# A change to a kernel

A Trainium2 kernel in Tile for eight cores. Each change is traced through the code before it is run; then its result is given, and at the end why.

## The inputs

From the reference program:

~~~python
kernel_name = 'mk_macaron_d1_jaxref_r8_faab82'
_drawn_inputs = setup_float32
def setup_float32(seed: int=0):
    np.random.seed(seed)
    _w = jnp.asarray
    def _L0_attn_setup():
        import jax, jax.numpy as jnp
        import numpy as np
        B, S, D = (2, 256, 256)
        H, HD = (16, 128)
        NEG_INF = -1e+30
        def _rope_tables(seq_len, head_dim):
            freqs = 1.0 / 10000.0 ** (np.arange(0, head_dim, 2, dtype=np.float32) / head_dim)
            pos = np.arange(seq_len, dtype=np.float32)
            ang = np.outer(pos, freqs)
            return (jnp.asarray(np.cos(ang)), jnp.asarray(np.sin(ang)))
        def _apply_rope(x, cos, sin):
            x1 = x[..., 0::2]
            x2 = x[..., 1::2]
            rx1 = x1 * cos - x2 * sin
            rx2 = x1 * sin + x2 * cos
            return jnp.stack([rx1, rx2], axis=-1).reshape(x.shape)
        key = jax.random.key(0)
        ks = jax.random.split(key, 5)
        scale = 1.0 / np.sqrt(D)
        return {'x': jax.random.normal(ks[0], (B, S, D), dtype=jnp.float32), 'Wq': jax.random.normal(ks[1], (D, H * HD), dtype=jnp.float32) * scale, 'Wk': jax.random.normal(ks[2], (D, H * HD), dtype=jnp.float32) * scale, 'Wv': jax.random.normal(ks[3], (D, H * HD), dtype=jnp.float32) * scale, 'Wo': jax.random.normal(ks[4], (H * HD, D), dtype=jnp.float32) * scale}
    _L0_attn_in = _L0_attn_setup()
    def _L0_ffn_setup():
        import jax, jax.numpy as jnp
        import numpy as np
        NUM_EXPERTS = 4
        key = jax.random.key(0)
        k1, k2, k3 = jax.random.split(key, 3)
        B, N, H = (8, 256, 256)
        E = NUM_EXPERTS
        I = H * 4 // E
        x = jax.random.normal(k1, (B, N, H), dtype=jnp.float32)
        gate_up_proj = jax.random.normal(k2, (E, H, 2 * I), dtype=jnp.float32) * 0.02
        down_proj = jax.random.normal(k3, (E, I, H), dtype=jnp.float32) * 0.02
        return {'x': x, 'gate_up_proj': gate_up_proj, 'down_proj': down_proj}
    _L0_ffn_in = _L0_ffn_setup()
    _d = {'L0_attn_x': _L0_attn_in['x'], 'L0_attn_Wq': _L0_attn_in['Wq'], 'L0_attn_Wk': _L0_attn_in['Wk'], 'L0_attn_Wv': _L0_attn_in['Wv'], 'L0_attn_Wo': _L0_attn_in['Wo'], 'L0_ffn_gate_up_proj': _L0_ffn_in['gate_up_proj'], 'L0_ffn_down_proj': _L0_ffn_in['down_proj']}
    _x0 = _d['L0_attn_x']
    _d['L0_attn_x'] = jax.random.normal(jax.random.fold_in(jax.random.key(0), 1), (4, 1024, 256), dtype=_x0.dtype)
    del _x0
    return _d
def setup_float32(seed=0):
    import zlib
    import numpy as np
    out = dict(_drawn_inputs(seed))
    spreads = {}
    factors = {'L0_ffn_gate_up_proj': 3.498, 'L0_ffn_down_proj': 3.497}
    for name, (base, spread) in spreads.items():
        noise = np.random.default_rng([zlib.crc32(name.encode()), seed]).standard_normal(out[name].shape)
        drawn = base * np.exp(spread * noise) if base else spread * noise
        out[name] = jnp.asarray(drawn.astype(out[name].dtype))
    for name, factor in factors.items():
        out[name] = (out[name] * factor).astype(out[name].dtype)
    return out
def setup_inputs():
    return {k: jnp.asarray(v).astype(jnp.bfloat16) for k, v in setup_float32(0).items()}
~~~

## The kernel

This version passes the check below.

~~~python
import contextlib
import numpy as np
import ml_dtypes
import concourse.bass as bass
from concourse import mybir
from concourse.replica_groups import get_cc_xor_peer_info
BF = mybir.dt.bfloat16
F32 = mybir.dt.float32
I32 = mybir.dt.int32
AF = mybir.ActivationFunctionType
OP = mybir.AluOpType
ET = mybir.EngineType
P = 128
S = 1024
D = 256
NH = 8
SCALE = 1.0 / np.sqrt(128.0)
EPS = 1e-5
GRAM = 2.0 ** -7
LIMIT = 78.0
def input_shard_spec():
    return {}
def _tables():
    freqs = 1.0 / 10000.0 ** (np.arange(0, P, 2, dtype=np.float32) / P)
    ang = np.outer(np.arange(S, dtype=np.float32), freqs)
    cos, sin = np.cos(ang).T, np.sin(ang).T
    c = np.repeat(cos, 2, axis=0)
    s = np.repeat(sin, 2, axis=0)
    s[0::2] *= -1.0
    return np.concatenate([c, s], axis=1).astype(ml_dtypes.bfloat16)
def _recompute(tc, ins, out, tab_d, id_d):
    nc = tc.nc
    x, wq, wk, wv, wo = (ins["L0_attn_" + n] for n in ("x", "Wq", "Wk", "Wv", "Wo"))
    gup, dnp = ins["L0_ffn_gate_up_proj"], ins["L0_ffn_down_proj"]
    with (
        tc.tile_pool(name="fc", bufs=1) as fc,
        tc.tile_pool(name="fw", bufs=2) as fw,
        tc.tile_pool(name="fs", bufs=2, space=bass.MemoryType.PSUM) as fs,
        tc.tile_pool(name="fm", bufs=2, space=bass.MemoryType.PSUM) as fm,
        tc.tile_pool(name="ft", bufs=2, space=bass.MemoryType.PSUM) as ft,
    ):
        def wide(shape):
            return fs.tile(shape, F32, name="fs", tag="fs")
        def mid(shape):
            return fm.tile(shape, F32, name="fm", tag="fm")
        ident = fc.tile([P, P], BF, name="f_ident")
        nc.gpsimd.dma_start(out=ident[:], in_=id_d[:, :])
        tab = fc.tile([P, 2, S], BF, name="f_tab")
        nc.gpsimd.dma_start(out=tab[:], in_=tab_d[:, :].rearrange("p (c s) -> p c s", c=2))
        gu = fc.tile([P, 4, 2, 512], BF, name="f_gu")
        dn = fc.tile([P, 4, 2, D], BF, name="f_dn")
        for e in range(4):
            nc.gpsimd.dma_start(out=gu[:, e], in_=gup[e, :, :].rearrange("(k p) f -> p k f", p=P))
            nc.gpsimd.dma_start(out=dn[:, e], in_=dnp[e, :, :].rearrange("(k p) f -> p k f", p=P))
        nhalf = fc.tile([P, 1], F32, name="f_nhalf")
        nc.gpsimd.memset(nhalf[:], -0.5)
        xs = fc.tile([P, 8, D], BF, name="f_xs")
        x1 = fc.tile([P, 8, D], F32, name="f_x1")
        ys = fc.tile([P, 8, D], BF, name="f_ys")
        h2T = fc.tile([P, 2, S], BF, name="f_h2T")
        qT = fc.tile([P, S], BF, name="f_qT")
        kT = fc.tile([P, S], BF, name="f_kT")
        v_sb = fc.tile([P, 8, P], BF, name="f_v")
        ctxT = fc.tile([P, S], BF, name="f_ctxT")
        mask = fc.tile([P, 8, S], BF, name="f_mask")
        nc.gpsimd.memset(mask[:], 0.0)
        for i in range(8):
            nc.gpsimd.affine_select(out=mask[:, i, :], in_=mask[:, i, :], pattern=[[-1, S]], compare_op=OP.is_ge, fill=-1e30, base=i * P, channel_multiplier=1)
        def norm_flip(src):
            st = fw.tile([P, 6], F32, name="f_st")
            mv = fw.tile([P, 2], F32, name="f_mv")
            nc.vector.bn_stats(out=st[:], in_=src)
            nc.vector.bn_aggr(out=mv[:], in_=st[:])
            rs = fw.tile([P, 1], F32, name="f_rs")
            nc.vector.tensor_scalar(out=rs[:], in0=mv[:, 1:2], scalar1=EPS, scalar2=None, op0=OP.add)
            nc.gpsimd.tensor_tensor(out=rs[:], in0=rs[:], in1=nhalf[:], op=OP.pow)
            h = fw.tile([P, D], BF, name="f_h")
            nc.vector.tensor_scalar(out=h[:], in0=src, scalar1=mv[:, 0:1], scalar2=rs[:], op0=OP.subtract, op1=OP.mult)
            ps = ft.tile([P, 2, P], BF, name="ft", tag="ft")
            for k in range(2):
                nc.tensor.transpose(out=ps[:, k, :], in_=h[:, k * P:(k + 1) * P], identity=ident[:])
            return ps
        def at(t, i):
            return t[:, bass.ds(i, 1), :].rearrange("p a d -> p (a d)")
        def ffn(src, dst):
            with tc.For_i(0, 4) as e:
                hT = fw.tile([P, 2, 256], BF, name="f_hT")
                for f in range(2):
                    nc.scalar.copy(out=hT[:, :, f * P:(f + 1) * P], in_=norm_flip(at(src, 2 * e + f))[:])
                g_ps = wide([P, 4, 256])
                for c in range(4):
                    for k in range(2):
                        nc.tensor.matmul(g_ps[:, c, :], lhsT=at(gu[:, :, k, c * P:(c + 1) * P], e), rhs=hT[:, k, :], start=(k == 0), stop=(k == 1))
                th = fw.tile([P, 2, 256], F32, name="f_th")
                nc.scalar.activation(th[:], g_ps[:, 0:2], AF.Tanh, scale=0.5)
                nc.vector.scalar_tensor_tensor(out=th[:], in0=th[:], scalar=1.0, in1=g_ps[:, 0:2], op0=OP.add, op1=OP.mult)
                it = fw.tile([P, 2, 256], BF, name="f_it")
                nc.vector.tensor_tensor(out=it[:], in0=g_ps[:, 2:4], in1=th[:], op=OP.mult)
                for f in range(2):
                    d_ps = mid([P, D])
                    for c in range(2):
                        nc.tensor.matmul(d_ps[:], lhsT=it[:, c, f * P:(f + 1) * P], rhs=at(dn[:, :, c, :], e), start=(c == 0), stop=(c == 1))
                    nc.vector.scalar_tensor_tensor(out=at(dst, 2 * e + f), in0=d_ps[:], scalar=0.25, in1=at(src, 2 * e + f), op0=OP.mult, op1=OP.add)
        with tc.For_i(0, 4) as b:
            xv = x[bass.ds(b, 1), :, :].rearrange("b (f p e) d -> e p (b f) d", f=2, e=4)
            ov = out[bass.ds(b, 1), :, :].rearrange("b (f p e) d -> e p (b f) d", f=2, e=4)
            for e in range(4):
                nc.gpsimd.dma_start(out=xs[:, 2 * e:2 * e + 2, :], in_=xv[e])
            ffn(xs, x1)
            hv = h2T[:].rearrange("p k (f q e) -> p k e f q", f=2, e=4)
            with tc.For_i(0, 4) as e:
                for f in range(2):
                    nc.vector.tensor_copy(out=hv[:, :, bass.ds(e, 1), f, :].rearrange("p k e q -> p k (e q)"), in_=norm_flip(at(x1, 2 * e + f))[:])
            with tc.For_i(0, 2048, P) as c0:
                wh = fw.tile([P, 3, 2, P], BF, name="f_wh")
                for n, w in enumerate((wq, wk, wv)):
                    nc.gpsimd.dma_start(out=wh[:, n], in_=w[:, bass.ds(c0, P)].rearrange("(k p) f -> p k f", p=P))
                woh = fw.tile([P, D], BF, name="f_woh")
                nc.gpsimd.dma_start(out=woh[:], in_=wo[bass.ds(c0, P), :])
                for n, dst in enumerate((qT, kT)):
                    qb = fw.tile([P, S], BF, name="f_qb")
                    for t in range(2):
                        ps = mid([P, 512])
                        for k in range(2):
                            nc.tensor.matmul(ps[:], lhsT=wh[:, n, k, :], rhs=h2T[:, k, t * 512:(t + 1) * 512], start=(k == 0), stop=(k == 1))
                        nc.scalar.copy(out=qb[:, t * 512:(t + 1) * 512], in_=ps[:])
                    qs = fw.tile([P, S], BF, name="f_qs")
                    a = qb[:].rearrange("(i two) f -> i two f", two=2)
                    s = qs[:].rearrange("(i two) f -> i two f", two=2)
                    nc.gpsimd.dma_start(out=s[:, 0], in_=a[:, 1])
                    nc.gpsimd.dma_start(out=s[:, 1], in_=a[:, 0])
                    nc.vector.tensor_tensor(out=qb[:], in0=qb[:], in1=tab[:, 0, :], op=OP.mult)
                    nc.vector.tensor_tensor(out=qs[:], in0=qs[:], in1=tab[:, 1, :], op=OP.mult)
                    nc.vector.tensor_tensor(out=dst[:], in0=qb[:], in1=qs[:], op=OP.add)
                for j in range(8):
                    ps = mid([P, P])
                    for k in range(2):
                        nc.tensor.matmul(ps[:], lhsT=h2T[:, k, j * P:(j + 1) * P], rhs=wh[:, 2, k, :], start=(k == 0), stop=(k == 1))
                    nc.scalar.copy(out=v_sb[:, j, :], in_=ps[:])
                with tc.For_i(0, 8) as i:
                    ps = wide([P, S])
                    for a in range(0, S, 512):
                        nc.tensor.matmul(ps[:, a:a + 512], lhsT=qT[:, bass.ds(i * P, P)], rhs=kT[:, a:a + 512], start=True, stop=True)
                    sc = fw.tile([P, S], F32, name="f_sc")
                    nc.vector.scalar_tensor_tensor(out=sc[:], in0=ps[:], scalar=float(SCALE), in1=at(mask, i), op0=OP.mult, op1=OP.add)
                    m = fw.tile([P, 1], F32, name="f_m")
                    nc.vector.reduce_max(out=m[:], in_=sc[:], axis=mybir.AxisListType.X)
                    nc.vector.tensor_scalar(out=m[:], in0=m[:], scalar1=-1.0, scalar2=None, op0=OP.mult)
                    pe = fw.tile([P, S], BF, name="f_pe")
                    l = fw.tile([P, 1], F32, name="f_l")
                    nc.scalar.activation(pe[:], sc[:], AF.Exp, bias=m[:], accum_out=l[:])
                    nc.vector.reciprocal(out=l[:], in_=l[:])
                    pT = fw.tile([P, 8, P], BF, name="f_pT")
                    for j in range(8):
                        tp = ft.tile([P, P], BF, name="ft", tag="ft")
                        nc.tensor.transpose(out=tp[:], in_=pe[:, j * P:(j + 1) * P], identity=ident[:])
                        nc.vector.tensor_copy(out=pT[:, j, :], in_=tp[:])
                    cps = mid([P, P])
                    for j in range(8):
                        nc.tensor.matmul(cps[:], lhsT=pT[:, j, :], rhs=v_sb[:, j, :], start=(j == 0), stop=(j == 7))
                    cx = fw.tile([P, P], BF, name="f_cx")
                    nc.vector.tensor_scalar(out=cx[:], in0=cps[:], scalar1=l[:], scalar2=None, op0=OP.mult)
                    tp = ft.tile([P, P], BF, name="ft", tag="ft")
                    nc.tensor.transpose(out=tp[:], in_=cx[:], identity=ident[:])
                    nc.scalar.copy(out=ctxT[:, bass.ds(i * P, P)], in_=tp[:])
                cv = ctxT[:].rearrange("p (f q e) -> p e f q", f=2, e=4)
                for e in range(4):
                    for f in range(2):
                        ps = mid([P, D])
                        nc.tensor.matmul(ps[:], lhsT=cv[:, e, f, :], rhs=woh[:], start=True, stop=True)
                        nc.vector.tensor_tensor(out=x1[:, 2 * e + f, :], in0=x1[:, 2 * e + f, :], in1=ps[:], op=OP.add)
            ffn(x1, ys)
            for e in range(4):
                nc.gpsimd.dma_start(out=ov[e], in_=ys[:, 2 * e:2 * e + 2, :])
def kernel(tc, ins, outs):
    nc = tc.nc
    out = outs[0]
    tab_d = nc.inline_tensor(_tables(), name="rope_tab")
    id_d = nc.inline_tensor(np.eye(P).astype(ml_dtypes.bfloat16), name="ident_tab")
    with tc.tile_pool(name="outer", bufs=1) as op_:
        flag = op_.tile([1, 1], I32, name="flag")
        _fast(tc, ins, out, tab_d, id_d, flag)
        bad = nc.values_load(flag[0:1, 0:1], min_val=0, max_val=1 << 17, skip_runtime_bounds_check_because="only compared with zero")
        with tc.If(bad > 0, preferred_fallthrough_block=False):
            _recompute(tc, ins, out, tab_d, id_d)
def _fast(tc, ins, out, tab_d, id_d, flag):
    nc = tc.nc
    x, wq, wk, wv, wo = (ins["L0_attn_" + n] for n in ("x", "Wq", "Wk", "Wv", "Wo"))
    gup, dnp = ins["L0_ffn_gate_up_proj"], ins["L0_ffn_down_proj"]
    with (
        tc.tile_pool(name="const", bufs=1) as cp,
        tc.tile_pool(name="work", bufs=2) as wp,
        tc.tile_pool(name="ptp", bufs=3) as ptp,
        tc.tile_pool(name="sps", bufs=2, space=bass.MemoryType.PSUM) as sp_,
        tc.tile_pool(name="mps", bufs=2, space=bass.MemoryType.PSUM) as mp_,
        tc.tile_pool(name="small", bufs=2, space=bass.MemoryType.PSUM) as smallp,
    ):
        def s_ps(shape, dtype=F32):
            return sp_.tile(shape, dtype, name="s", tag="s")
        def m_ps(shape, dtype=F32):
            return mp_.tile(shape, dtype, name="m", tag="m")
        def small(shape, dtype=F32):
            return smallp.tile(shape, dtype, name="small", tag="small")
        pid = nc.sync.partition_id()
        bidx = pid // 2
        par = pid % 2
        x_sb = cp.tile([P, 4, D], BF, name="x_sb")
        xb = x[bass.ds(bidx, 1), :, :].rearrange("b (k q e r) d -> e r q (b k) d", k=4, e=2, r=2)
        def xload(k0, k1):
            for e in range(2):
                nc.sync.dma_start(out=x_sb[e * 64:(e + 1) * 64, k0:k1, :], in_=xb[e, bass.ds(par, 1), :, k0:k1, :].rearrange("r q k d -> (r q) k d"))
        apid = nc.scalar.partition_id()
        apar = nc.scalar.snap(apid % 2)
        nc.scalar.dma_start(
            out=x_sb[64:128, 0:1, :],
            in_=x[bass.ds(apid // 2, 1), :, :].rearrange("b (k q e r) d -> e r q (b k) d", k=4, e=2, r=2)[1, bass.ds(apar, 1), :, 0:1, :].rearrange("r q k d -> (r q) k d"),
        )
        nc.sync.dma_start(out=x_sb[0:64, 0:1, :], in_=xb[0, bass.ds(par, 1), :, 0:1, :].rearrange("r q k d -> (r q) k d"))
        xload(1, 4)
        ident = cp.tile([P, P], BF, name="ident")
        nc.scalar.dma_start(out=ident[:], in_=id_d[:, :])
        gu2 = cp.tile([P, 2, 2, 512], BF, name="gu2")
        for e in range(2):
            nc.sync.dma_start(out=gu2[:, e], in_=gup[bass.ds(par + 2 * e, 1), :, :].rearrange("e (k p) f -> p (e k) f", p=P))
        dn2 = cp.tile([P, 2, 2, D], BF, name="dn2")
        for e in range(2):
            nc.sync.dma_start(out=dn2[:, e], in_=dnp[bass.ds(par + 2 * e, 1), :, :].rearrange("e (k p) f -> p (e k) f", p=P))
        wg = cp.tile([P, 2, 2, 256], BF, name="wg")
        for i, w in enumerate((wq, wk)):
            nc.sync.dma_start(out=wg[:, i], in_=w[:, bass.ds(pid * 256, 256)].rearrange("(k p) f -> p k f", p=P))
        wq_sb = cp.tile([P, 2, 1024], BF, name="wq_sb")
        wk_sb = cp.tile([P, 2, 1024], BF, name="wk_sb")
        wv_sb = cp.tile([P, 2, 1024], BF, name="wv_sb")
        for w_sb, w in ((wv_sb, wv), (wq_sb, wq), (wk_sb, wk)):
            nc.sync.dma_start(out=w_sb[:], in_=w[:, bass.ds(par * 1024, 1024)].rearrange("(k p) f -> p k f", p=P))
        tab = cp.tile([P, 2, S], BF, name="tab")
        nc.sync.dma_start(out=tab[:], in_=tab_d[:, :].rearrange("p (c s) -> p c s", c=2))
        wo_sb = cp.tile([P, NH, D], BF, name="wo_sb")
        vpar = nc.vector.partition_id() % 2
        v_own = nc.vector.snap(vpar)
        v_peer = nc.vector.snap(1 - vpar)
        early = cp.tile([P, 2], F32, name="early")
        nc.vector.memset(early[:, bass.ds(v_own, 1)], 0.0)
        nc.vector.memset(early[:, bass.ds(v_peer, 1)], 0.0)
        nhalf = cp.tile([P, 4], F32, name="nhalf")
        nc.gpsimd.memset(nhalf[:], -0.5)
        zero = cp.tile([P, 512], BF, name="zero")
        nc.vector.memset(zero[:], 0.0)
        warm = cp.tile([P, 4], F32, name="warm")
        nc.scalar.activation(warm[:], nhalf[:], AF.Silu)
        x1 = cp.tile([P, 4, D], F32, name="x1")
        hx = cp.tile([P, 4, D], BF, name="hx")
        hr = cp.tile([P, 4, D], BF, name="hr")
        h2T = [cp.tile([P, 2, 256], BF, name="h2T%d" % b) for b in range(4)]
        qT = cp.tile([P, NH, S], BF, name="qT")
        kT = cp.tile([P, NH, S], BF, name="kT")
        v_sb = cp.tile([P, 8, NH, 130], BF, name="v_sb")
        nc.gpsimd.memset(v_sb[:, :, :, 128:129], 1.0)
        ctxT = cp.tile([P, NH, S], BF, name="ctxT")
        rl = cp.tile([P, NH, 8], F32, name="rl")
        rbuf = cp.tile([P, 4, D], BF, name="rbuf")
        wsb = cp.tile([P, 4, D], BF, name="wsb")
        ybuf = cp.tile([P, 4, D], BF, name="ybuf")
        gbuf = cp.tile([P, 4, 8, D], BF, name="gbuf")
        nc.vector.memset(flag[:], 0)
        ones = cp.tile([P, P], BF, name="ones")
        peak = cp.tile([P, 8, 4], F32, name="peak")
        fscale = cp.tile([P, 1], F32, name="fscale")
        safe = cp.tile([P, 1], F32, name="safe")
        root32 = cp.tile([P, 4], F32, name="root32")
        nc.gpsimd.memset(root32[:], 1.0 / 32)
        tabg = cp.tile([P, 2, S], BF, name="tabg")
        nc.gpsimd.memset(ones[:], 1.0)
        def stats(src, n):
            st = wp.tile([P, n, 6], F32, name="st", tag="st%d" % n, bufs=4)
            mv = wp.tile([P, n, 2], F32, name="mv", tag="mv%d" % n, bufs=4)
            for k in range(n):
                nc.vector.bn_stats(out=st[:, k, :], in_=src[:, k, :])
            for k in range(n):
                nc.vector.bn_aggr(out=mv[:, k, :], in_=st[:, k, :])
            return mv
        def rstd(mv, n):
            rs = wp.tile([P, n], F32, name="rs", tag="rs%d" % n, bufs=4)
            nc.vector.tensor_scalar(out=rs[:], in0=mv[:, :, 1], scalar1=EPS, scalar2=None, op0=OP.add)
            nc.gpsimd.tensor_tensor(out=rs[:], in0=rs[:], in1=nhalf[:, :n], op=OP.pow)
            return [(mv[:, k, 0:1], rs[:, k:k + 1]) for k in range(n)]
        def apply(dst, src, ms, eng=nc.vector):
            eng.tensor_scalar(out=dst, in0=src, scalar1=ms[0], scalar2=ms[1], op0=OP.subtract, op1=OP.mult)
        def popcount(v):
            return bin(v).count("1")
        def peer(arm, xor):
            return get_cc_xor_peer_info(arm.logical, xor, node_id_4=arm.node_id_4)
        def send(cc, sem, arm, xor, dst, src):
            pi = peer(arm, xor)
            cc.remote_dma(dst, src, remote_sem=cc.sems[sem], pid=pi.peer_pid, routing_id=pi.peer_routing_id, dma_engine_mask=pi.peer_dma_mask)
        def swap(cc, sem, dst, src):
            for arm in tc.SwitchCoreId([ET.Pool], n=128):
                send(cc, sem, arm, 1, dst, src)
                cc.wait_inc(cc.sems[sem], popcount(peer(arm, 1).peer_dma_mask), acquire=[dst])
        def flip_in(h):
            ps = small([P, 2, P], BF)
            for k in range(2):
                nc.tensor.transpose(out=ps[:, k, :], in_=h[:, k * P:(k + 1) * P], identity=ident[:])
            return ps
        def ffn_up(hT):
            gu_ps = m_ps([P, 4, 2, 64])
            for c in range(4):
                for e in range(2):
                    for k in range(2):
                        nc.tensor.matmul(gu_ps[:, c, e, :], lhsT=gu2[:, e, k, c * P:(c + 1) * P], rhs=hT[:, k, e * 64:(e + 1) * 64], start=(k == 0), stop=(k == 1))
            return gu_ps
        def ffn_down(d_ps, it):
            for e in range(2):
                for c in range(2):
                    nc.tensor.matmul(d_ps[e * 64:(e + 1) * 64, :], lhsT=it[:, c, e, :], rhs=dn2[:, e, c, :], start=(c == 0), stop=(c == 1))
        def front(b, cc):
            src, dst = x_sb[:, b, :], x1[:, b, :]
            v = {}
            def ln_stats(o):
                v["st"] = wp.tile([P, 6], F32, name="st", tag="st", bufs=8)
                v["mv"] = wp.tile([P, 2], F32, name="mv", tag="mv", bufs=8)
                nc.vector.bn_stats(out=v["st"][:], in_=o)
                nc.vector.bn_aggr(out=v["mv"][:], in_=v["st"][:])
            def ln_eps():
                v["rs"] = wp.tile([P, 1], F32, name="rs", tag="rs", bufs=8)
                nc.vector.tensor_scalar(out=v["rs"][:], in0=v["mv"][:, 1:2], scalar1=EPS, scalar2=None, op0=OP.add)
            def ln_pow():
                nc.gpsimd.tensor_tensor(out=v["rs"][:], in0=v["rs"][:], in1=nhalf[:, :1], op=OP.pow)
            def ln_apply(o, eng=nc.vector):
                v["h"] = wp.tile([P, D], BF, name="h", tag="h", bufs=6)
                apply(v["h"][:], o, (v["mv"][:, 0:1], v["rs"][:]), eng)
            def t_flip():
                v["ps"] = flip_in(v["h"])
            def t_c():
                v["hT"] = wp.tile([P, 2, P], BF, name="hT", tag="hT", bufs=4)
                nc.scalar.copy(out=v["hT"][:], in_=v["ps"][:])
            def t_d():
                v["gu"] = ffn_up(v["hT"])
            def t_e():
                v["th"] = wp.tile([P, 2, 2, 64], F32, name="th1", tag="th1", bufs=4)
                nc.scalar.activation(v["th"][:], v["gu"][:, 0:2], AF.Silu)
            def t_f():
                v["it"] = wp.tile([P, 2, 2, 64], BF, name="it1", tag="it1", bufs=4)
                nc.vector.tensor_tensor(out=v["it"][:], in0=v["gu"][:, 2:4], in1=v["th"][:], op=OP.mult)
            def t_g():
                v["d"] = s_ps([P, D])
                ffn_down(v["d"], v["it"])
            def t_h():
                nc.vector.scalar_tensor_tensor(out=dst, in0=v["d"][:], scalar=0.5, in1=src, op0=OP.mult, op1=OP.add)
            def t_i():
                ln_stats(dst)
                ln_eps()
            def t_o():
                nc.scalar.copy(out=hx[:, b], in_=v["ps"][:].rearrange("p k q -> p (k q)"))
            def t_p():
                swap(cc, b, hr[:, b], hx[:, b])
            to = h2T[b][:].rearrange("p k (q e r) -> p r k e q", r=2, e=2)
            def t_q():
                nc.scalar.copy(out=to[:, bass.ds(apar, 1)].rearrange("p r k e q -> p (r k) e q"), in_=hx[:, b].rearrange("p (k e q) -> p k e q", k=2, e=2))
            def t_r():
                nc.vector.tensor_copy(out=to[:, bass.ds(v_peer, 1)].rearrange("p r k e q -> p (r k) e q"), in_=hr[:, b].rearrange("p (k e q) -> p k e q", k=2, e=2))
            return dict(
                S=lambda: (ln_stats(src), ln_eps()), R=ln_eps, P=ln_pow, a=lambda: ln_apply(src, nc.vector), b=t_flip, c=t_c, d=t_d, e=t_e, f=t_f, g=t_g,
                h=t_h, i=t_i, l=ln_pow, m=lambda: ln_apply(dst), n=t_flip, o=t_o, p=t_p, q=t_q, r=t_r,
            )
        def score_bound(cc):
            v = {}
            def gram(i):
                if i == 0:
                    v["g"] = small([P, 4, P])
                for h in range(2):
                    for k in range(2):
                        w = wg[:, i, k, h * P:(h + 1) * P]
                        nc.tensor.matmul(v["g"][:, 2 * i + h, :], lhsT=w, rhs=w, start=(k == 0), stop=(k == 1))
            def evac(n):
                v["a"] = wp.tile([P, 4, P], BF, name="gram", tag="gram", bufs=2)
                if n == 0:
                    nc.scalar.mul(out=v["a"][:], in_=v["g"][:], mul=GRAM)
                else:
                    nc.scalar.copy(out=v["a"][:], in_=v["g"][:])
            def square():
                v["g"] = small([P, 4, P])
                for n in range(4):
                    nc.tensor.matmul(v["g"][:, n, :], lhsT=v["a"][:, n, :], rhs=v["a"][:, n, :], start=True, stop=True)
            def square_elems():
                v["sq"] = wp.tile([P, 4, P], BF, name="gramsq", bufs=1)
                nc.scalar.activation(v["sq"][:], v["g"][:], AF.Square)
            def col_sums():
                v["c"] = small([P, 4])
                for n in range(4):
                    nc.tensor.matmul(v["c"][:, n:n + 1], lhsT=v["sq"][:, n, :], rhs=ones[:, 0:1], start=True, stop=True)
            def z0():
                v["cb"] = wp.tile([P, 4], BF, name="colsum", bufs=1)
                nc.vector.tensor_copy(out=v["cb"][:], in_=v["c"][:])
            def z1():
                v["t"] = small([P, 4])
                nc.tensor.matmul(v["t"][:], lhsT=ones[:], rhs=v["cb"][:], start=True, stop=True)
            def z2():
                v["r"] = wp.tile([P, 4], F32, name="root", bufs=1)
                nc.vector.tensor_scalar(out=v["r"][:], in0=v["t"][:], scalar1=2.0 ** -120, scalar2=None, op0=OP.max)
            def z3():
                nc.gpsimd.tensor_tensor(out=v["r"][:], in0=v["r"][:], in1=root32[:], op=OP.pow)
            def b0():
                cc.remote_dma_broadcast_einops(peak[:], v["r"][:], remote_sem=cc.sems[12], repeat="R p f -> S p R f")
            def c0():
                cc.wait_inc(cc.sems[12], 16, acquire=[peak[:]])
            def z4():
                mx = wp.tile([P, 2], F32, name="peakmax", bufs=1)
                nc.vector.tensor_reduce(out=mx[:], in_=peak[:].rearrange("p r (i h) -> p i r h", i=2), op=OP.max, axis=mybir.AxisListType.XY)
                nc.vector.tensor_tensor(out=safe[:], in0=mx[:, 0:1], in1=mx[:, 1:2], op=OP.mult)
                nc.vector.reciprocal(out=safe[:], in_=safe[:])
                nc.vector.tensor_scalar(out=safe[:], in0=safe[:], scalar1=float(LIMIT * GRAM / (1.04 * D * SCALE)), scalar2=1.0, op0=OP.mult, op1=OP.min)
                nc.vector.tensor_scalar(out=flag[:], in0=safe[0:1, :], scalar1=1.0, scalar2=None, op0=OP.is_lt)
                nc.vector.tensor_scalar(out=fscale[:], in0=safe[:], scalar1=float(SCALE), scalar2=None, op0=OP.mult)
            def t0():
                nc.vector.tensor_scalar(out=tabg[:], in0=tab[:], scalar1=safe[:], scalar2=None, op0=OP.mult)
            return dict(
                G0=lambda: gram(0), G1=lambda: gram(1), E0=lambda: evac(0), E1=lambda: evac(1), E2=lambda: evac(2), H0=square, H1=square, H2=square,
                U0=square_elems, Y0=col_sums, Z0=z0, Z1=z1, Z2=z2, Z3=z3, Z4=z4, B0=b0, C0=c0, T0=t0,
            )
        def proj_mm(h, t, i, qb, ev=True):
            w_sb = (wq_sb, wk_sb)[i]
            ps = m_ps([P, 512])
            for c in range(2):
                for k in range(2):
                    nc.tensor.matmul(ps[:, c * 256:(c + 1) * 256], lhsT=w_sb[:, k, h * P:(h + 1) * P], rhs=h2T[2 * t + c][:, k, :], start=(k == 0), stop=(k == 1))
            if ev:
                nc.scalar.copy(out=qb[:, i], in_=ps[:])
            return ps
        def qb_tile():
            return wp.tile([P, 2, 512], BF, name="qb", tag="qb", bufs=4)
        def rope_a(qb, t):
            qs = rope_swap(qb)
            return qs, rope_cos(qb, t)
        def rope_swap(qb):
            qs = wp.tile([P, 2, 512], BF, name="qs", tag="qs", bufs=4)
            a = qb[:].rearrange("(i two) c f -> i two c f", two=2)
            s = qs[:].rearrange("(i two) c f -> i two c f", two=2)
            nc.sync.dma_start(out=s[:, 0], in_=a[:, 1])
            nc.sync.dma_start(out=s[:, 1], in_=a[:, 0])
            return qs
        def rope_cos(qb, t, tab=tabg):
            cos = tab[:, 0:1, t * 512:(t + 1) * 512].broadcast_to([P, 2, 512])
            qc = wp.tile([P, 2, 512], BF, name="qc", tag="qc", bufs=3)
            nc.gpsimd.tensor_tensor(out=qc[:], in0=qb[:], in1=cos, op=OP.mult)
            return qc
        def rope_b(h, t, qs, qc, tab=tabg):
            sin = tab[:, 1:2, t * 512:(t + 1) * 512].broadcast_to([P, 2, 512])
            nc.vector.tensor_tensor(out=qs[:], in0=qs[:], in1=sin, op=OP.mult)
            for i, dst in enumerate((qT, kT)):
                nc.vector.tensor_tensor(out=dst[:, h, t * 512:(t + 1) * 512], in0=qc[:, i], in1=qs[:, i], op=OP.add)
        def proj_v(i, c, ev=True):
            ps = m_ps([P, 512])
            for k in range(2):
                nc.tensor.matmul(ps[:], lhsT=h2T[i // 2][:, k, (i % 2) * P:(i % 2 + 1) * P], rhs=wv_sb[:, k, c * 512:(c + 1) * 512], start=(k == 0), stop=(k == 1))
            if ev:
                v_evac(i, c, ps)
            return ps
        def v_evac(i, c, ps):
            eng = nc.scalar.copy if c else nc.vector.tensor_copy
            eng(out=v_sb[:, i, c * 4:c * 4 + 4, 0:128], in_=ps[:].rearrange("p (h d) -> p h d", d=P))
        mark = {}
        order = "A0 A1 A2 B0 A3 C0 A4 B1 A5 C1 A6 A7 B2 B3 C2 B4 B5 B6 B7 C3 C4 C5 C6 C7".split()
        items = [(int(o[1]), "AB".index(o[0])) for o in order if o[0] in "AB"]
        def raw(u):
            return (u.h, u.q0 // 512) in items[:4]
        class Unit:
            def __init__(self, h, q0, nt):
                self.h, self.q0, self.nt, self.t0 = h, q0, nt, q0 // P
                kt = list(range(self.t0 + nt))
                w = {j: min(nt, self.t0 + nt - j) * P for j in kt}
                groups, cur, tot = [], [], 0
                for j in kt:
                    if tot + w[j] > 1024:
                        groups.append(cur)
                        cur, tot = [], 0
                    cur.append(j)
                    tot += w[j]
                groups.append(cur)
                self.w, self.groups = w, groups[::-1]
                self.total = sum(w.values())
                self.off, self.col, self.pv, self.cx = 0, {}, None, None
            def start(self):
                self.pt = ptp.tile([P, 1920 + 128], BF, name="pt", tag="pt")
            def scores(self, g):
                h, pt, qe = self.h, self.pt, self.q0 + self.nt * P
                ps = s_ps([P, 1024])
                o, off = 0, self.off
                for j in self.groups[g]:
                    w = self.w[j]
                    mark["pe"] = nc.tensor.matmul(ps[:, o:o + w], lhsT=kT[:, h, j * P:(j + 1) * P], rhs=qT[:, h, qe - w:qe], start=True, stop=True).ins
                    self.col[j] = off + o + w - self.nt * P
                    o += w
                nc.scalar.activation(pt[:, off:off + o], ps[:, 0:o], AF.Exp, bias=-6.0, scale=fscale[:] if raw(self) else float(SCALE))
                dg = [j for j in self.groups[g] if j >= self.t0]
                for a in range(0, len(dg), 2):
                    j = dg[a]
                    step = self.w[j]
                    c0 = self.col[j] + (j - self.t0) * P
                    v = pt[:, c0:c0 + 2 * step].rearrange("p (a b) -> p a b", b=step)[:, :, 0:P]
                    nc.gpsimd.affine_select(out=v, in_=v, pattern=[[0, 2], [1, P]], compare_op=OP.is_ge, fill=0.0, base=0, channel_multiplier=-1)
                self.off += o
            def context(self, i):
                h = self.h
                i2, ii = divmod(i, 2)
                if i == 0:
                    self.cx = wp.tile([P, 4, P], BF, name="cx", tag="cx", bufs=3)
                if ii == 0:
                    self.pv = small([P, 2, 130])
                pv = self.pv
                js = list(range(self.t0 + i + 1))
                for n, j in enumerate(js):
                    c0 = self.col[j] + i * P
                    nc.tensor.matmul(pv[:, ii, 0:129], lhsT=self.pt[:, c0:c0 + P], rhs=v_sb[:, j, h, 0:129], start=(n == 0), stop=(n == len(js) - 1))
                if ii:
                    a = self.t0 + i2 * 2
                    r = rl[:, h, a:a + 2]
                    nc.vector.reciprocal(out=r, in_=pv[:, :, 128])
                    mark["dve"] = nc.vector.tensor_tensor(out=self.cx[:, i2 * 2:i2 * 2 + 2, :], in0=pv[:, :, 0:128], in1=r.unsqueeze(2).broadcast_to([P, 2, P]), op=OP.mult).ins
            def flip(self):
                tp = small([P, 4, P], BF)
                for i in range(self.nt):
                    nc.tensor.transpose(out=tp[:, i, :], in_=self.cx[:, i, :], identity=ident[:])
                nb = self.nt // 2
                nc.vector.tensor_copy(
                    out=ctxT[:, self.h, self.q0:self.q0 + self.nt * P].rearrange("p (b r e q) -> p b e r q", b=nb, r=2, e=2),
                    in_=tp[:, 0:self.nt].rearrange("p a f -> p (a f)").rearrange("p (b q e r) -> p b e r q", b=nb, r=2, e=2),
                )
        part = {}
        def wo_mm(b, h0, h1):
            po = m_ps([P, 2, D])
            for r in range(2):
                for h in range(h0, h1):
                    nc.tensor.matmul(po[:, r, :], lhsT=ctxT[:, h, b * 256 + r * P:b * 256 + (r + 1) * P], rhs=wo_sb[:, h, :], start=(h == h0), stop=(h == h1 - 1))
            own = po[:, bass.ds(v_own, 1), :].rearrange("p r d -> p (r d)")
            oth = po[:, bass.ds(v_peer, 1), :].rearrange("p r d -> p (r d)")
            if h1 < NH:
                po_o = wp.tile([P, D], F32, name="part_o", tag="part_o", bufs=1)
                po_p = wp.tile([P, D], F32, name="part_p", tag="part_p", bufs=1)
                nc.vector.tensor_copy(out=po_p[:], in_=oth)
                nc.vector.tensor_tensor(out=po_o[:], in0=own, in1=x1[:, b], op=OP.add)
                part[b] = (po_o, po_p)
                return
            ow = wp.tile([P, D], F32, name="ow", tag="ow", bufs=2)
            if b in part:
                po_o, po_p = part[b]
                nc.vector.tensor_tensor(out=wsb[:, b], in0=oth, in1=po_p[:], op=OP.add)
                nc.vector.tensor_tensor(out=ow[:], in0=own, in1=po_o[:], op=OP.add)
            else:
                nc.vector.tensor_copy(out=wsb[:, b], in_=oth)
                nc.vector.tensor_tensor(out=ow[:], in0=own, in1=x1[:, b], op=OP.add)
            part[b] = ow
        def post(b, cc):
            ow = part[b]
            swap(cc, 4 + b, rbuf[:, b], wsb[:, b])
            yield
            yield
            x2 = wp.tile([P, D], F32, name="x2", tag="x2", bufs=2)
            nc.vector.tensor_tensor(out=x2[:], in0=ow[:], in1=rbuf[:, b], op=OP.add)
            h3 = wp.tile([P, D], BF, name="h3", tag="h3", bufs=2)
            (ms,) = rstd(stats(x2[:].unsqueeze(1), 1), 1)
            yield
            if b < 2:
                yield
            apply(h3[:], x2[:], ms)
            yield
            ps = flip_in(h3)
            hT = wp.tile([P, 2, P], BF, name="hT3", tag="hT3", bufs=2)
            nc.scalar.copy(out=hT[:], in_=ps[:])
            yield
            gu_ps = ffn_up(hT)
            th = wp.tile([P, 2, 2, 64], F32, name="th", tag="th", bufs=2)
            nc.scalar.activation(th[:], gu_ps[:, 0:2], AF.Tanh, scale=0.5)
            nc.vector.scalar_tensor_tensor(out=th[:], in0=th[:], scalar=1.0, in1=gu_ps[:, 0:2], op0=OP.add, op1=OP.mult)
            it = wp.tile([P, 2, 2, 64], BF, name="it", tag="it", bufs=2)
            nc.vector.tensor_tensor(out=it[:], in0=gu_ps[:, 2:4], in1=th[:], op=OP.mult)
            yield
            d_ps = m_ps([P, D])
            ffn_down(d_ps, it)
            nc.vector.scalar_tensor_tensor(out=ybuf[:, b], in0=d_ps[:], scalar=0.25, in1=x2[:], op0=OP.mult, op1=OP.add)
            yield
            for arm in tc.SwitchCoreId([ET.Pool, ET.SP] + [ET.Activation] * (b == 3), n=128):
                me = arm.logical % 8
                send(cc, 8 + b, arm, me, gbuf[:, b, me, :], ybuf[:, b])
                if me == 0:
                    n = sum(popcount(get_cc_xor_peer_info(arm.logical ^ m, m, node_id_4=arm.node_id_4).peer_dma_mask) for m in range(8))
                    cc.wait_inc(cc.sems[8 + b], n, acquire=[gbuf[:, b]])
                    for e in range(2):
                        (nc.scalar if e and b == 3 else nc.sync).dma_start(
                            out=out[:, b * 256:(b + 1) * 256, :].rearrange("b (q e r) d -> e q b (r d)", e=2, r=2)[e],
                            in_=gbuf[e * 64:(e + 1) * 64, b].rearrange("q (b r) d -> q b (r d)", r=2),
                        )
            yield
        with tc.collective(replica_groups=[list(range(8))], shared_outs=[hr[:], rbuf[:], gbuf[:], peak[:]], sems=13) as cc:
            spec = dict(A=(0, 4), B=(512, 2), C=(768, 2))
            units = [Unit(int(o[1]), *spec[o[0]]) for o in order]
            use = [n for n, o in enumerate(order) if o[0] in "AB"]
            last = {k: max(n for n, o in enumerate(order) if o[0] == k) for k in "ABC"}
            pend = []
            state = dict(nproj=0)
            def project():
                n = state["nproj"]
                state["nproj"] += 1
                if n >= len(items):
                    return
                h, t = items[n]
                qb = qb_tile()
                yield
                for i in range(2):
                    proj_mm(h, t, i, qb)
                    yield
                pend.append((h, t, *rope_a(qb, t)))
            def rope_fin():
                if pend:
                    rope_b(*pend.pop(0))
            def run(g):
                for _ in g:
                    pass
            def v_tile(i):
                for c in range(2):
                    proj_v(i, c)
            seq = (
                "S0 P0 S1 a0 P1 S2 z z z z z b0 c0 a1 P2 S3 z z z z z d0 a2 b1 P3 e0 z b2 c1 f0 c2 z z z d1 a3 d2 e1 g0 f1 e2 b3 G0 h0 c3 G1 f2 g1 i0 E0 d3 h1 l0 H0 i1 "
                "e3 g2 E1 m0 l1 f3 z z n0 h2 H1 o0 m1 z g3 E2 i2 p0 n1 q0 h3 z H2 o1 l2 i3 q1 U0 p1 m2 r0 z z z z z z Y0 l3 n2 V01 Z0 o2 m3 q2 Z1 V00 p2 r1 W01 Z2 n3 "
                "W00 Z3 z J01 o3 q3 B0 z J00 K01 r2 p3 z J11 K00 z J10 D0 M0 K11 z J20 K10 r3 D1 z J21 K20 C0 M1 z J31 K21 Z4 T0 J30 D2 K31 N0 V41 K30 M2 D3 V40 W41 N1 "
                "V51 W40 M3 W51 N2 V50 V61 W50 W61 N3 V60 V71 W60 W71 V70 V21 W70 W21 V20 V31 W20 W31 V30 V11 W30 W11 V10 W10 "
            ).split()
            fr = [front(b, cc) for b in range(4)]
            bound = score_bound(cc)
            hold = {}
            def task(n):
                k, i = n[0], int(n[1]) if len(n) > 1 else 0
                if k == "z":
                    spin(1, 256)
                elif k == "V":
                    hold[n[1:]] = proj_v(i, int(n[2]), False)
                elif k == "W":
                    v_evac(i, int(n[2]), hold[n[1:]])
                elif k == "J":
                    hold["J" + n[1:]] = proj_mm(*items[i], int(n[2]), None, False)
                elif k == "K":
                    if "qb%d" % i not in hold:
                        hold["qb%d" % i] = qb_tile()
                    nc.scalar.copy(out=hold["qb%d" % i][:, int(n[2])], in_=hold["J" + n[1:]][:])
                elif k == "D":
                    hold["qs%d" % i] = rope_swap(hold["qb%d" % i])
                elif k == "M":
                    hold["qc%d" % i] = rope_cos(hold["qb%d" % i], items[i][1], tab if i < 4 else tabg)
                elif k == "N":
                    rope_b(*items[i], hold["qs%d" % i], hold["qc%d" % i], tab if i < 4 else tabg)
                elif k in "GEHUYZBCT":
                    bound[n]()
                else:
                    fr[i][k]()
            with tc.manual_schedule(engines={ET.PE, ET.Activation, ET.DVE, ET.Pool}):
                idle = s_ps([P, 1024])
                def spin(n, w):
                    for _ in range(n):
                        nc.tensor.matmul(idle[:, 0:w], lhsT=zero[:, 0:P], rhs=zero[:, 0:w], start=True, stop=True)
                spin(14, 512)
                for n in seq:
                    task(n)
            state["nproj"] = 4
            LEAD = 5
            vq = []
            posts = []
            def tick():
                with contextlib.ExitStack() as es:
                    for i in mark.values():
                        es.enter_context(tc.issue_after(i))
                    for p in list(posts):
                        try:
                            next(p)
                        except StopIteration:
                            posts.remove(p)
            prev = pprev = None
            for n, u in enumerate(units):
                if n == 4:
                    nc.sync.dma_start(out=wo_sb[:], in_=wo[bass.ds(par * 1024, 1024), :].rearrange("(h p) f -> p h f", p=P))
                pj = project() if state["nproj"] < len(use) and use[state["nproj"]] <= n + LEAD else iter(())
                next(pj, None)
                u.start()
                nctx = prev.nt if prev else 0
                per = max(1, nctx // 2)
                for g in range(2):
                    u.scores(g)
                    if g == 0 and pprev:
                        pprev.flip()
                    for i in range(g * per, min(nctx, (g + 1) * per)):
                        prev.context(i)
                        if i == g * per and g == 0:
                            rope_fin()
                    if g == 0 and not prev:
                        rope_fin()
                    next(pj, None)
                    if n >= 1 and vq:
                        proj_v(*vq.pop(0))
                    tick()
                next(pj, None)
                pprev, prev = prev, u
                if n == last['A'] + 2:
                    for b in range(2):
                        wo_mm(b, 0, NH)
                        posts.append(post(b, cc))
                if n == last['B'] + 2:
                    wo_mm(2, 0, NH)
                    posts.append(post(2, cc))
                if n == 23:
                    wo_mm(3, 0, 6)
            pprev.flip()
            for g in range(2):
                prev.context(g)
            prev.flip()
            while posts:
                tick()
            wo_mm(3, 6, NH)
            last = post(3, cc)
            next(last)
            idle2 = s_ps([P, 512])
            for _ in range(12):
                nc.tensor.matmul(idle2[:], lhsT=zero[:, 0:P], rhs=zero[:], start=True, stop=True)
            for _ in last:
                pass
~~~

## The check

Each version is built for the chip and then run in the instruction-level simulator with its race detector on. The run must end, and the outputs must be finite and agree with the reference within bounds. A version can fail by a data race, a semaphore race, a deadlock, NaN or inf, wrong values, a read of memory that it has not written, or a refusal by the build. The simulator fills memory that was never written with NaN and refuses most reads of bytes that still belong to an earlier tile. Tile gives a tile its slot at its first write; tiles of one tag take their slots in the order in which the code first writes them, while other ready work may be reordered; a deadlock over slots is found when the kernel is built. The race detector takes semaphore waits and drains, with what follows from them, as order. Queue order serves between TensorE's matmuls and transposes, except in the row-tile case below; on another engine it does not order a compute instruction's write after an earlier compute instruction's read, whatever the distance. It also counts as data races, when nothing orders them, two engines on one PSUM bank and 32-partition quadrant, reads included; two matmuls from different row tiles of one tiling mode into one bank and quadrant; and two Pool instructions in which different Q7 cores both read or both write the same 16 partitions, the cores being counted from each operand's start partition. A wait on an engine's compute instruction covers its earlier compute instructions. Most reads of SBUF or PSUM bytes last written under another tensor's name are refused, padding included.

## Change 1, to the kernel above

~~~diff
--- before.py
+++ after.py
@@ -463,7 +463,7 @@
         order = "A0 A1 A2 B0 A3 C0 A4 B1 A5 C1 A6 A7 B2 B3 C2 B4 B5 B6 B7 C3 C4 C5 C6 C7".split()
         items = [(int(o[1]), "AB".index(o[0])) for o in order if o[0] in "AB"]
         def raw(u):
-            return (u.h, u.q0 // 512) in items[:4]
+            return (u.h, u.q0 // 512) in items[:1]
         class Unit:
             def __init__(self, h, q0, nt):
                 self.h, self.q0, self.nt, self.t0 = h, q0, nt, q0 // P
@@ -620,10 +620,10 @@
                 for c in range(2):
                     proj_v(i, c)
             seq = (
-                "S0 P0 S1 a0 P1 S2 z z z z z b0 c0 a1 P2 S3 z z z z z d0 a2 b1 P3 e0 z b2 c1 f0 c2 z z z d1 a3 d2 e1 g0 f1 e2 b3 G0 h0 c3 G1 f2 g1 i0 E0 d3 h1 l0 H0 i1 "
+                "S0 P0 S1 a0 P1 S2 z z z z z b0 c0 a1 P2 S3 z z z z z d0 a2 b1 P3 e0 z b2 c1 f0 c2 z z z d1 a3 g0 e1 d2 f1 G0 h0 e2 b3 G1 i0 c3 g1 E0 f2 d3 l0 h1 H0 i1 "
                 "e3 g2 E1 m0 l1 f3 z z n0 h2 H1 o0 m1 z g3 E2 i2 p0 n1 q0 h3 z H2 o1 l2 i3 q1 U0 p1 m2 r0 z z z z z z Y0 l3 n2 V01 Z0 o2 m3 q2 Z1 V00 p2 r1 W01 Z2 n3 "
-                "W00 Z3 z J01 o3 q3 B0 z J00 K01 r2 p3 z J11 K00 z J10 D0 M0 K11 z J20 K10 r3 D1 z J21 K20 C0 M1 z J31 K21 Z4 T0 J30 D2 K31 N0 V41 K30 M2 D3 V40 W41 N1 "
-                "V51 W40 M3 W51 N2 V50 V61 W50 W61 N3 V60 V71 W60 W71 V70 V21 W70 W21 V20 V31 W20 W31 V30 V11 W30 W11 V10 W10 "
+                "W00 Z3 z J01 o3 q3 p3 z J00 K01 r2 B0 z J20 K00 z J21 D0 r3 M0 K20 z J10 K21 z J11 D2 K10 C0 z J30 K11 Z4 T0 J31 D1 K30 N0 M2 V40 K31 V41 D3 W40 W41 "
+                "M1 V51 N2 V50 W51 V61 W50 M3 N1 W61 V60 V71 W60 W71 N3 V70 V11 W70 W11 V10 V21 W10 W21 V20 V30 W20 W30 V31 W31 "
             ).split()
             fr = [front(b, cc) for b in range(4)]
             bound = score_bound(cc)
@@ -645,9 +645,9 @@
                 elif k == "D":
                     hold["qs%d" % i] = rope_swap(hold["qb%d" % i])
                 elif k == "M":
-                    hold["qc%d" % i] = rope_cos(hold["qb%d" % i], items[i][1], tab if i < 4 else tabg)
+                    hold["qc%d" % i] = rope_cos(hold["qb%d" % i], items[i][1], tab if i < 1 else tabg)
                 elif k == "N":
-                    rope_b(*items[i], hold["qs%d" % i], hold["qc%d" % i], tab if i < 4 else tabg)
+                    rope_b(*items[i], hold["qs%d" % i], hold["qc%d" % i], tab if i < 1 else tabg)
                 elif k in "GEHUYZBCT":
                     bound[n]()
                 else:
~~~

### Trace

1. The hunks.
 - `raw` now tests `items[:1]`. This decides which units use `scale=fscale[:]` in the Exp.
 - `seq`, first string: the tokens from `d1 a3` to `i1` are reordered. It touches, among others, tags `m`, `s`, `small` and `hT`.
 - `seq`, third and fourth strings: `B0` moves behind `p3`; items run 0, 2, 1, 3; the V/W pairs are reordered. It touches tags `m`, `qb`, `qs`, `qc`, plus sems 3 and 12.
 - Tasks M and N use `tab` only for `i < 1`, else `tabg`.

2. Is every token kept? The first string holds d1 a3 g0 e1 d2 f1 G0 h0 e2 b3 G1 i0 c3 g1 E0 f2 d3 l0 h1 H0 i1, the old set. In the rest, J, K occur for 0–3 × 0,1; D, M, N for 0–3; V and W for tiles 1–7 × 0,1, with tile 0 earlier. Nothing is lost or doubled.

3. Front order. e1 follows d1, f1 follows e1, and g1 follows f1. d2, e2, f2 run in order. b3 follows a3, then c3, then d3. g0→h0→i0→l0 and g1→h1→i1 hold. H0 follows E0, and E0 follows G0 and G1. Every producer precedes its reader.

4. Slots in that stretch. Tag `s` has 2 slots and `idle` holds one until the last `z`. So g0 takes the other, h0 frees it before g1, and h1 frees it before g2. Tag `m`: d1 and d2 are live, f1 and f2 precede d3. Tag `small`: c2 has freed b2; G0 takes one slot, b3 the other; G1 writes the same tile as G0; c3 and E0 free both before H0. No slot is requested ahead of its release.

5. Tag `m` in the later strings, 2 slots, each evacuation set against the allocation two later:
 - J01, J00; K01 before J20; K00 before J21; K20 before J10; K21 before J11; K10 before J30; K11 before J31; K30 before V40; K31 before V41.
 - W40 before V51, W41 before V50, W51 before V61, W50 before V60, W61 before V71, W60 before V70, W71 before V11.
 - At the end, W70 before V10, W11 before V21, W10 before V20, W21 before V30, W20 before V31.
 All evacuations come first, so PE never waits on something queued behind itself.

6. Ropes. D0 follows K01 and K00; D2 follows K20 and K21; D1 follows K10 and K11; D3 follows K30 and K31. `qc` has `bufs=3`: M0, M2, M1 fill it, and M3 needs one back. N0 is already past on DVE, waiting on D0 and M0. `qb` and `qs` have 4 each for 4 items.

7. Is `tabg` read before it is written? T0 is `nc.vector.tensor_scalar(out=tabg[:], in0=tab[:]...` and sits before M2, the first `tabg` reader, then N2, M1, M3, N1, N3. M0 and N0 use `tab`. Tile tracks the Pool read after the DVE write. `safe` comes from Z4 directly before T0.

8. Could the engines form a cycle around C0? Pool runs Z3, p3, B0, M0, C0, M2, M1, M3. DVE runs r2, r3, Z4, T0, N0, W40, N2, W50, N1. Z4 waits on C0; C0 waits on all cores' B0; B0 waits on Z3 and on this core's p3. p3's wait needs the peer's p3, behind o3 and earlier work only. M0 before C0 needs K00 and K01, from J00 and J01, with h2T[0] and h2T[1] complete after r0 and r1. None depends on T0. J30 needs h2T[2..3], from r2, q2, r3, q3, all ahead. The chain is acyclic on each core and across cores.

9. Does moving B0 disturb semaphores? p3 uses `cc.sems[3]`, B0 and C0 use `cc.sems[12]`, distinct. The count of 16 and the target `peak` are as they were; the first local read of `peak` is Z4, behind `acquire=[peak[:]]`. `v["r"]` has one buffer and no later writer.

10. Values. Item 0 is (0, 0), so only A0 is raw: q and k unscaled, the Exp scaled by `safe*SCALE`. A1 and A2 take `tabg` on both sides, giving safe² · SCALE. B0 and C0 now combine scaled q with head 0's raw early keys (safe) and scaled later keys (safe²). Does this mixed scaling corrupt softmax? With `safe` equal to 1 by `op1=OP.min`, `tabg` is an exact bf16 copy of `tab` and `fscale` equals SCALE, so values match. With `safe` below 1, `flag` is 1 and `_recompute` rewrites the output. Every score keeps at least one factor of `safe`, so the exponent stays within the bound.

11. PSUM banks and row tiles. No matmul changes its shape or partitions. Reads and writes of each bank are dependent through their tile, so no new pair of engines meets unordered.

12. Weighing. The riskiest new accesses are the reads of `tabg` by items 1–3, closed by T0 standing before M2, and the mixed scale in B0/C0, closed by `min` with 1.0 and the flag. Slots and cross-core order close by count. The forecast is that this version passes.

Verdict before the run: it passes the check (chance of passing: 93 in 100).

### Result

The version passed the check.

## Why change 1 passed

A near version read memory that it had not written, or went out of bounds:

~~~text
concourse.bass_interp.WorkerFailure: Worker process crashed during simulation: 1 (exit code 1), 2 (exit code 1), 3 (exit code 1), 4 (exit code 1), 5 (exit code 1), 6 (exit code 1), 7 (exit code 1), 8 (exit code 1)
Worker 1 raised RuntimeError: Attempt to read data for sbuf tensor tabg_180 (id: 42) accessed memory that's uninitialized
(The other workers' errors are in this exception's `raised`, and on stderr.)
~~~

From that version to this one:

~~~diff
--- before.py
+++ after.py
@@ -621,8 +621,8 @@
                     proj_v(i, c)
             seq = (
-                "S0 P0 S1 a0 P1 S2 z z z z z b0 c0 a1 P2 S3 z z z z z d0 a2 b1 P3 e0 z b2 c1 f0 c2 z z z d1 a3 d2 e1 g0 f1 e2 b3 G0 h0 c3 G1 f2 g1 i0 E0 d3 h1 l0 H0 i1 "
+                "S0 P0 S1 a0 P1 S2 z z z z z b0 c0 a1 P2 S3 z z z z z d0 a2 b1 P3 e0 z b2 c1 f0 c2 z z z d1 a3 g0 e1 d2 f1 G0 h0 e2 b3 G1 i0 c3 g1 E0 f2 d3 l0 h1 H0 i1 "
                 "e3 g2 E1 m0 l1 f3 z z n0 h2 H1 o0 m1 z g3 E2 i2 p0 n1 q0 h3 z H2 o1 l2 i3 q1 U0 p1 m2 r0 z z z z z z Y0 l3 n2 V01 Z0 o2 m3 q2 Z1 V00 p2 r1 W01 Z2 n3 "
-                "W00 Z3 z J01 o3 q3 B0 z J00 K01 r2 p3 z J11 K00 z J10 D0 M0 K11 z J20 K10 r3 D1 z J21 K20 C0 M1 z J31 K21 Z4 T0 J30 D2 K31 N0 V41 K30 M2 D3 V40 W41 N1 "
-                "V51 W40 M3 W51 N2 V50 V61 W50 W61 N3 V60 V71 W60 W71 V70 V21 W70 W21 V20 V31 W20 W31 V30 V11 W30 W11 V10 W10 "
+                "W00 Z3 z J01 o3 q3 p3 z J00 K01 r2 B0 z J20 K00 z J21 D0 r3 M0 K20 z J10 K21 z J11 D2 K10 C0 z J30 K11 Z4 T0 J31 D1 K30 N0 M2 V40 K31 V41 D3 W40 W41 "
+                "M1 V51 N2 V50 W51 V61 W50 M3 N1 W61 V60 V71 W60 W71 N3 V70 V11 W70 W11 V10 V21 W10 W21 V20 V30 W20 W30 V31 W31 "
             ).split()
             fr = [front(b, cc) for b in range(4)]
~~~

Items 1 to 3 now take `tabg` in both rope tasks, because M and N read `tab if i < 1 else tabg`. Only `t0` fills `tabg`, through `nc.vector.tensor_scalar(out=tabg[:], ...)`. Under `tc.manual_schedule` the tasks are traced in the order of `seq`, so every `tabg` reader must stand after T0.

The new string has `C0 z J30 K11 Z4 T0 J31 D1 K30 N0 M2`. M2, the first reader of `tabg`, follows T0, and M1 and M3 come later. The rope tasks before T0, which are D0, M0 and D2, do not touch `tabg`: M0 reads `tab`, and D0 and D2 only swap rows of `qb` into `qs`.

The near version already had the new table choice but the old order, `C0 M1 z J31 K21 Z4 T0`. There M1, on Pool, read `tabg` before any write to it, so Tile had no earlier writer to order it behind. All eight workers crashed, and the error printed for Worker 1 names `tabg_180` as uninitialized. The message does not name the instruction, but M1 is the only `tabg` reader ahead of T0, so the read is M1's.

The kernel before the change had that same order and was protected by `tab if i < 4 else tabg`. The rule, that an instruction such as M1's `tensor_tensor` may not read memory never written, comes from the check and its message.

On a chip. No chip run of this version is shown, and a pass in the simulator leaves that open.

The trace in hindsight. The forecast was right. Step 7 decided it by placing T0 before M2.

Step 7 misorders the readers after M2: "then N2, M1, M3, N1, N3". The string gives `M1 V51 N2`, so the order is M1, N2, M3, N1, N3; the conclusion stands.

Step 8 says "C0 waits on all cores' B0". By default `cc.wait_inc` executes nothing and holds no engine; it is the later read of `peak` in Z4 that waits for the count. The same holds for "p3's wait": the read of `hr` in r3 waits for the peer's data, not Pool at p3. The acyclic result survives.

In step 5, the allocation two after V60 is V70, and W60 does precede V70, so the conclusion on tag `m` stands. The slot counts of steps 4 and 5 recount correctly. The result settles the doubts over slots, cross-core order and values for this input. It does not show the branch with `safe` below 1 giving right values (not run as far as the result shows).

To carry over. When a change moves early tasks onto a table computed later, list each reader of that table in the hand-written schedule and check that it stands after the task that writes it; here M1 had to move behind T0.
